# A change to a kernel

A Trainium2 kernel in raw Bass. Each change is traced through the code before it is run; then its result is given, and at the end why.

## The inputs

From the reference program:

~~~python
kernel_name = 'mk_lm_tower_d2_tok_ids1024_r4_724232'
~~~

The reference program's inputs, by name, type and shape:

~~~text
x: int32 [8, 256]
L0_tok_symbol_table: float32 [250, 256]
L0_tok_level_emb: float32 [4, 256]
L0_tok_prec_emb: float32 [7, 256]
L0_tok_scale_weights: float32 [5]
L0_tok_freq_adjust: float32 [128]
L0_tok_comb_weights: float32 [5]
L0_attn_w: float32 [256]
L0_attn_u: float32 [256]
L0_attn_mix_k: float32 [256]
L0_attn_mix_v: float32 [256]
L0_attn_mix_r: float32 [256]
L0_attn_Wk: float32 [256, 256]
L0_attn_Wv: float32 [256, 256]
L0_attn_Wr: float32 [256, 256]
L0_attn_Wo: float32 [256, 256]
L0_ffn_w1: float32 [1024, 256]
L0_ffn_conv_w: float32 [1024, 1, 3]
L0_ffn_conv_b: float32 [1024]
L0_ffn_w2: float32 [256, 1024]
L1_attn_w_attn: float32 [256, 768]
L1_attn_b_attn: float32 [768]
L1_attn_w_proj: float32 [256, 256]
L1_attn_b_proj: float32 [256]
L1_ffn_clip_x: float32 [1]
L1_ffn_clip_down: float32 [1]
L1_ffn_w_gate: float32 [704, 256]
L1_ffn_w_up: float32 [704, 256]
L1_ffn_w_down: float32 [256, 704]
~~~

## The kernel

This version passes the check below. Parts that the changes do not touch are left out, as marked.

~~~python
from contextlib import ExitStack
import numpy as np
import concourse.bass as bass
from concourse import mybir
F32, BF16, I32 = mybir.dt.float32, mybir.dt.bfloat16, mybir.dt.int32
ALU, ACT, AX = mybir.AluOpType, mybir.ActivationFunctionType, mybir.AxisListType
P = 128
B, S, D = 8, 256, 256
TT = S // P
DC = D // P
V = 250
HID, HC = 1024, 8
H, HD = 16, 16
SLOT = 32
QC = H * SLOT // P
FF, FC = 704, 6
CH = 4
NCAND = 8 * CH
ROWS = H * TT
FULL_NEWTON = 20
GROUPS = ((0, 10), (10, 16))
SUM_TOL = 2.0 ** -15
NEWTON = 4
MAGIC = 12582912.0
NEG = -1e30
EPS = 1e-5
ATTN_SCALE = 0.25
TWO_PI_HI, TWO_PI_MID, TWO_PI_LO = 6.28125, 0.0019350051879882812, 3.0199157663e-07
class Chain:
    def __init__(self, eng, sem):
        self.eng, self.sem, self.base, self.n, self.total = eng, sem, 0, 0, 0
    def enter(self, i, per, times):
        self.total += self.n
        self.base = self.total + i * per
        self.n, self.per, self.times = 0, per, times
    def leave(self):
        assert self.n == self.per, (self.n, self.per)
        self.total += self.per * self.times
        self.base, self.n = self.total, 0
    def inc(self, ins):
        ins.then_inc(self.sem, 1)
        self.n += 1
    def sync(self):
        self.eng.wait_ge(self.sem, self.base + self.n)
    def step(self, ins):
        self.inc(ins)
        self.sync()
    def sync_apart(self, scratch):
        self.sync()
        self.inc(self.eng.memset(scratch, 0.0))
DEBUG = None
def tower(nc, d, out):
    ctx = ExitStack()
    with ctx:
        def sb(name, shape, dt=F32):
            return ctx.enter_context(nc.sbuf_tensor(name, shape, dt))
        def sem(name):
            return ctx.enter_context(nc.semaphore(name))
        bank = [ctx.enter_context(nc.psum_tensor(f"bank{i}", [P, 512], F32)) for i in range(8)]
        class Arena:
            def __init__(self, tensor):
                self.tensor, self.at = tensor, 0
            def take(self, shape, dt=F32):
                n = int(np.prod(shape))
                words = n if dt == F32 else n // 2
                ap = self.tensor[:, self.at:self.at + words]
                self.at += words
                assert self.at <= self.tensor.shape[1], self.at
                if dt != F32:
                    ap = ap.bitcast(dt)
                if len(shape) > 1:
                    names = " ".join(f"d{i}" for i in range(len(shape)))
                    ap = ap.rearrange(f"p ({names}) -> p {names}", **{f"d{i}": n for i, n in enumerate(shape)})
                return ap
            def back(self, at=0):
                self.at = at
# ... lines 77 to 98 left out
        h = sb("h", [P, B * TT, D])
        h3 = sb("h3", [P, B * TT, D])
        xn4 = sb("xn4", [P, B * TT, D])
        work = sb("work", [P, 19872])
# ... lines 103 to 107 left out
        xn = sb("xn", [P, TT, D])
        early = Arena(h3[:].rearrange("p a b -> p (a b)"))
        w1f = early.take([DC, HID])
        w2f = early.take([HC, D])
# ... lines 112 to 156 left out
        wv = sb("wv", [P, DC, D])
        bqk = sb("bqk", [P, 2, QC])
        v_bias = sb("v_bias", [P, D])
        wproj = sb("wproj", [P, QC, D])
        b_proj = sb("b_proj", [P, D])
        inv_k = sb("inv_k", [P, 2, 8])
        xTg = room.take([DC, S])
        qT = room.take([QC, S])
        kT_s = room.take([QC, S])
        vA = room.take([TT, H * SLOT])
        z = room.take([H, 3 * P])
        thresholds_at = room.at
# ... lines 169 to 177 left out
        PT = room.take([4, 3 * P])
        yT = room.take([QC, S])
        flag = sb("flag", [1, 1], I32)
        sums = sb("sums", [P, B])
# ... lines 182 to 187 left out
        gusx = sb("gusx", [P, 2, FC])
        ds = sb("ds", [P, 2, DC])
        wguT = sb("wguT", [P, DC, 2 * FC * P], BF16)
        wdT = sb("wdT", [P, FC, D], BF16)
# ... lines 192 to 197 left out
        TB = 512
# ... lines 199 to 203 left out
        NTB = B * S // TB
# ... lines 205 to 229 left out
        a_r = sem("a_r")
        a_t = [sem(f"a_t{i}") for i in range(4)]
        a_e = [sem(f"a_e{i}") for i in range(5)]
        a_rw = sem("a_rw")
        a_o = sem("a_o")
        a_h = sem("a_h")
        f_sum = sem("f_sum")
        f_mean = sem("f_mean")
        f_w = sem("f_w")
        f_var = sem("f_var")
        f_rstd = sem("f_rstd")
        f_xq = sem("f_xq")
        f_xqT = sem("f_xqT")
        f_xqTs = sem("f_xqTs")
        f_dqr = sem("f_dqr")
        f_hid = [sem(f"f_hid{i}") for i in range(4)]
        f_deq = sem("f_deq")
        f_tap = sem("f_tap")
        f_conv = sem("f_conv")
        f_silu = sem("f_silu")
        f_cmax = sem("f_cmax")
        f_cmaxT = sem("f_cmaxT")
        f_s2 = sem("f_s2")
        f_s2r = sem("f_s2r")
        f_hq = sem("f_hq")
        f_o = sem("f_o")
        f_h = sem("f_h")
        g_var = sem("g_var")
        g_rstd = sem("g_rstd")
        g_xn = sem("g_xn")
        g_xT = sem("g_xT")
        g_xTs = sem("g_xTs")
        g_q = sem("g_q")
        g_k = sem("g_k")
        g_v = sem("g_v")
        g_qs = sem("g_qs")
        g_ks = sem("g_ks")
        g_vs = sem("g_vs")
        g_s = sem("g_s")
        g_z = sem("g_z")
        g_tau = sem("g_tau")
        g_p = sem("g_p")
        g_pT = sem("g_pT")
        g_pTs = sem("g_pTs")
        g_y = sem("g_y")
        g_ys = sem("g_ys")
        g_o = sem("g_o")
        g_h = sem("g_h")
        g_flag = sem("g_flag")
        newton_chain = sem("newton_chain")
        again_chain = sem("again_chain")
        w_q8 = sem("w_q8")
        w_q8T = sem("w_q8T")
        i_col = sem("i_col")
        i_row = sem("i_row")
        i_max = sem("i_max")
        i_all = sem("i_all")
        i_x = sem("i_x")
        i_xT = sem("i_xT")
        i_xTs = sem("i_xTs")
        i_g = sem("i_g")
# ... lines 291 to 299 left out
        LD_TOK, LD_W, LD_LATE = 16 * 13, 16 * 15, 16 * 2
        @block.sync
        def _(sp):
# ... lines 303 to 313 left out
            for dst, src in ((cols[:], d["cols"]), (wkvr[:], d["wkvr"]), (mask32, d["mask"]), (w1f[:], d["w1"]), (w2f[:], d["w2"]),
                             (conv[:], d["conv"]), (wdf[:], d["wd"]),
                             (clips[:], d["clips"].partition_broadcast(P)), (wqk[:], d["wqk"]), (wv[:], d["wv"]),
                             (bqk[:], d["bqk"]), (v_bias[:], d["v_bias"].partition_broadcast(P)),
                             (wproj[:], d["wproj"]), (b_proj[:], d["b_proj"].partition_broadcast(P)),
                             (inv_k[:], d["inv_k"])):
                sp.dma_start(dst, src).then_inc(ld_w, 16)
# ... lines 321 to 333 left out
        def _(pool):
            pool.memset(neg_half[:], -0.5).then_inc(ones_set, 1)
            pool.wait_ge(ones_set, 1)
            def mixer_rsqrt(b):
                pool.wait_ge(a_var, b + 1)
                pool.tensor_tensor(rstd[:], veps[:], neg_half[:], ALU.pow).then_inc(a_rstd, 1)
            def ternary_rsqrt(b):
                pool.wait_ge(f_var, b + 1)
                pool.tensor_tensor(rstd_f[:], veps_f[:], neg_half[:], ALU.pow).then_inc(f_rstd, 1)
# ... lines 343 to 346 left out
            ternary_rsqrt(B - 1)
            def attention(first):
                def rsqrt(n):
                    pool.wait_ge(g_var, n)
                    pool.tensor_tensor(rstd[:], veps[:], neg_half[:], ALU.pow).then_inc(g_rstd, 1)
                with pool.Fori(0, 2 * B) as n:
                    rsqrt(n + (2 * first + 1))
            attention(0)
            pool.wait_ge(g_flag, 1)
# ... lines 356 to 359 left out
        def _(act):
# ... lines 361 to 367 left out
            def mixer_transposed(b):
                act.wait_ge(a_xT, b + 1)
                act.activation(xT[:, :, 1:S + 1], bank[0][:].rearrange("p (c s) -> p c s", c=DC),
                               ACT.Copy).then_inc(a_xTs, 1)
            def mixer_exponentials(b):
                for j, e in enumerate((e1, e2, e3, e4)):
                    act.wait_ge(a_t[j], b + 1)
                    act.activation(e[:], e[:], ACT.Exp).then_inc(a_e[j], 1)
                act.wait_ge(a_r, b + 1)
                act.activation(er[:], bank[3][:].rearrange("p (c s) -> p c s", c=DC), ACT.Exp,
                               scale=-1.0).then_inc(a_e[4], 1)
            def ternary_transposed(b):
                act.wait_ge(f_xqT, b + 1)
                act.activation(xqT[:], bank[7][:, 0:S].bitcast(BF16).rearrange("p (c s) -> p c s", c=DC),
                               ACT.Copy).then_inc(f_xqTs, 1)
                act.activation(dq_row[:], bank[7][:, S:2 * S], ACT.Copy).then_inc(f_dqr, 1)
            def middle_tap(b):
                act.wait_ge(f_deq, b + 1)
                for m in range(HC):
                    tap = act.activation(cv[:, m, :], hidT[:, m, 1:S + 1], ACT.Identity,
                                         bias=conv[:, m, 3:4], scale=conv[:, m, 1:2])
                tap.then_inc(f_tap, 1)
            def silu(b):
                act.wait_ge(f_conv, b + 1)
                act.activation(cv[:], cv[:], ACT.Silu).then_inc(f_silu, 1)
# ... lines 393 to 403 left out
            def queries_keys(i):
                act.wait_ge(g_xT, i + 1)
                act.activation(xTg[:], bank[2][:].rearrange("p (c s) -> p c s", c=DC), ACT.Copy)\
                   .then_inc(g_xTs, 1)
                for first, ready, dst, scale, done in ((0, g_q, qT, ATTN_SCALE, g_qs), (2, g_k, kT_s, 1.0, g_ks)):
                    act.wait_ge(ready, i + 1)
                    for m in range(QC):
                        ins = act.activation(dst[:, m, :], bank[first + m // 2][:, (m % 2) * S:(m % 2 + 1) * S],
                                             ACT.Identity, bias=bqk[:, first // 2, m:m + 1], scale=scale)
                    ins.then_inc(done, 1)
            def scores(i, n):
                act.wait_ge(g_s, i * H + (n + 1))
                act.activation(z[:, n, :], bank[2 + n % 2][:, 0:3 * P], ACT.Copy).then_inc(g_z, 1)
            def weigh(i, n):
                act.wait_ge(g_tau, i * len(GROUPS) + (1 if n < GROUPS[0][1] else 2))
                if n >= 4:
                    act.wait_ge(g_pT, i * H + (n - 3))
                for t, lo, hi in ((0, 0, P), (1, P, 3 * P)):
                    ins = act.activation(weights[:, n % 4, lo:hi], z[:, n, lo:hi], ACT.Relu,
                                         bias=ntau[:, 2 * n + t:2 * n + t + 1])
                ins.then_inc(g_p, 1)
            def transposed(i, n):
                act.wait_ge(g_pT, i * H + (n + 1))
                act.activation(PT[:, n % 4, :], bank[n % 2][:, 0:3 * P], ACT.Copy).then_inc(g_pTs, 1)
            def outputs(i, m):
                act.wait_ge(g_y, i * QC + (m + 1))
                act.activation(yT[:, m, :], bank[5 + m % 2][:, 0:S], ACT.Copy).then_inc(g_ys, 1)
            def heads(i, j):
# ... lines 432 to 443 left out
                if j is not None:
                    outputs(j, QC - 1)
            def attention(first):
                queries_keys(first)
                heads(first, None)
                with act.Fori(0, B - 1) as b:
                    queries_keys(b + (first + 1))
                    heads(b + (first + 1), b + first)
                heads(None, first + B - 1)
# ... lines 453 to 458 left out
            with act.Fori(0, NTB) as tb:
                act.wait_ge(i_xT, tb + 1)
                for m in range(DC):
                    ins = act.activation(xq4T[:, m, :], bank[m][:], ACT.Identity, bias=iota[:, 3:4])
                ins.then_inc(i_xTs, 1)
                for m in range(FC):
                    act.wait_ge(i_g, tb * FC + (m + 1))
# ... lines 466 to 470 left out
        def _(pe_):
            pe_.wait_ge(ld_tok, LD_TOK)
            for c, n in enumerate((P, V - P)):
                mm = pe_.matmul(bank[0][0:n, c * D:(c + 1) * D], prec_sel[:, c * P:c * P + n], prec[:],
                                start=True, stop=True)
            mm.then_inc(prec_mm, 1)
            pe_.wait_ge(tab_ready, 1)
            pe_.wait_ge(ld_w, LD_W)
            def embedding(b):
                pe_.wait_ge(a_onehot, b + 1)
                for t in range(TT):
                    n = 0
                    for c, k in enumerate((P, V - P, 4)):
                        for part in range(3):
                            if c < 2:
                                lhs = onehot[0:k, c, t * P:(t + 1) * P]
                            else:
                                lhs = oh_lv[0:k, bass.ds(b * S + t * P, P)]
                            mm = pe_.matmul(bank[0][:, t * D:(t + 1) * D], lhs, tab[0:k, c, part, :],
                                            start=(n == 0), stop=(n == 8))
                            n += 1
                mm.then_inc(a_emb, 1)
            def mixer_transposes(b):
                pe_.wait_ge(a_xn, b + 1)
                for t in range(TT):
                    for c in range(DC):
                        mm = pe_.transpose(bank[0][:, c * S + t * P:c * S + (t + 1) * P],
                                           xn[:, t, c * P:(c + 1) * P], ident[:])
                mm.then_inc(a_xT, 1)
            def mixer_projections(b):
                pe_.wait_ge(a_mix, b + 1)
                for j, done in ((0, a_k), (1, a_v), (2, a_r)):
                    for m in range(DC):
                        for c in range(DC):
                            mm = pe_.matmul(bank[1 + j][:, m * S:(m + 1) * S],
                                            wkvr[:, j, c, m * P:(m + 1) * P], xm[:, j, c, :],
                                            start=(c == 0), stop=(c == DC - 1))
                    mm.then_inc(done, 1)
            def mixer_output(b):
                pe_.wait_ge(a_rw, b + 1)
                for t in range(TT):
                    for c in range(DC):
                        mm = pe_.matmul(bank[0][:, t * D:(t + 1) * D], rw[:, c, t * P:(t + 1) * P],
                                        wkvr[:, 3, c, :], start=(c == 0), stop=(c == DC - 1))
                mm.then_inc(a_o, 1)
            def ternary_transposes(b):
                pe_.wait_ge(f_xq, b + 1)
                xqT_ps = bank[7][:, 0:S].bitcast(BF16)
                for t in range(TT):
                    for c in range(DC):
                        pe_.transpose(xqT_ps[:, c * S + t * P:c * S + (t + 1) * P],
                                      xq[:, t, c * P:(c + 1) * P], ident16[:])
                for t in range(TT):
                    mm = pe_.transpose(bank[7][:, S + t * P:S + (t + 1) * P],
                                       dq[:, t:t + 1].broadcast_to([P, P]), ident[:])
                mm.then_inc(f_xqT, 1)
            def hidden(b):
                pe_.wait_ge(f_xqTs, b + 1)
                pe_.wait_ge(f_dqr, b + 1)
                for m in range(HC):
                    for c in range(DC):
                        mm = pe_.matmul(bank[4 + m // 2][:, (m % 2) * S:(m % 2 + 1) * S],
                                        w1q[:, c, m * P:(m + 1) * P], xqT[:, c, :],
                                        start=(c == 0), stop=(c == DC - 1))
                    if m % 2:
                        mm.then_inc(f_hid[m // 2], 1)
            def token_maxima(b):
                pe_.wait_ge(f_cmax, b + 1)
                for t in range(TT):
                    mm = pe_.transpose(bank[4][:, t * P:(t + 1) * P], cmax[:, t * P:(t + 1) * P], ident[:])
                mm.then_inc(f_cmaxT, 1)
            def token_scales(b):
                pe_.wait_ge(f_s2, b + 1)
                for t in range(TT):
                    mm = pe_.transpose(bank[5][:, t * P:(t + 1) * P],
                                       qscale[:, t:t + 1].broadcast_to([P, P]), ident[:])
                mm.then_inc(f_s2r, 1)
            def ternary_output(b):
                pe_.wait_ge(f_hq, b + 1)
                for t in range(TT):
                    for m in range(HC):
                        mm = pe_.matmul(bank[6][:, t * D:(t + 1) * D], hq[:, m, t * P:(t + 1) * P],
                                        w2q[:, m, :], start=(m == 0), stop=(m == HC - 1))
                mm.then_inc(f_o, 1)
# ... lines 555 to 558 left out
            pe_.wait_ge(f_sum, 1)
            pe_.matmul(bank[7][:, 0:2], ones[:], wsum[:, 0:2], start=True, stop=True).then_inc(f_mean, 1)
            pe_.wait_ge(f_w, 1)
            with pe_.Fori(0, B - 1) as b:
# ... lines 563 to 575 left out
            ternary_output(B - 1)
            def queries_keys(i, behind):
                pe_.wait_ge(g_xn, i + 1)
                if behind:
                    pe_.wait_ge(g_z, i * H)
                for t in range(TT):
                    for c in range(DC):
                        mm = pe_.transpose(bank[2][:, c * S + t * P:c * S + (t + 1) * P],
                                           xn[:, t, c * P:(c + 1) * P], ident[:])
                mm.then_inc(g_xT, 1)
                pe_.wait_ge(g_xTs, i + 1)
                for j, done in ((0, g_q), (1, g_k)):
                    for m in range(QC):
                        for c in range(DC):
                            mm = pe_.matmul(bank[2 * j + m // 2][:, (m % 2) * S:(m % 2 + 1) * S],
                                            wqk[:, j, c, m * P:(m + 1) * P], xTg[:, c, :],
                                            start=(c == 0), stop=(c == DC - 1))
                    mm.then_inc(done, 1)
            def scores(i, n):
                if n == 0:
                    pe_.wait_ge(g_ks, i + 1)
                if n >= 2:
                    pe_.wait_ge(g_z, i * H + (n - 1))
                r, m, o = slice(SLOT * (n % 4), SLOT * (n % 4) + HD), n // 4, bank[2 + n % 2]
                pe_.matmul(o[:, 0:P], qT[r, m, 0:P], kT_s[r, m, 0:P], start=True, stop=False,
                           skip_group_check=True)
                pe_.matmul(o[:, P:3 * P], qT[r, m, P:2 * P], kT_s[r, m, :], start=False, stop=False,
                           skip_group_check=True)
                pe_.matmul(o[:, 0:P], ident16[:], mask[:], start=False, stop=False, skip_group_check=True)
                pe_.matmul(o[:, 2 * P:3 * P], ident16[:], mask[:], start=False, stop=True,
                           skip_group_check=True).then_inc(g_s, 1)
            def transposed(j, n):
                pe_.wait_ge(g_p, j * H + (n + 1))
                if n == 0:
                    pe_.wait_ge(g_qs, j + 1)
                for k in range(3):
                    mm = pe_.transpose(bank[n % 2][:, k * P:(k + 1) * P], weights[:, n % 4, k * P:(k + 1) * P],
                                       ident[:])
                mm.then_inc(g_pT, 1)
            def values(j, n):
                m = n // 4
                if n == 0:
                    pe_.wait_ge(g_vs, j + 1)
                if n % 4 == 0 and m >= 2:
                    pe_.wait_ge(g_ys, j * QC + (m - 1))
                pe_.wait_ge(g_pTs, j * H + (n + 1))
                o, pT = bank[5 + m % 2][SLOT * (n % 4):SLOT * (n % 4 + 1), 0:S], PT[:, n % 4, :]
                pe_.matmul(o, vA[:, 0, n * SLOT:(n + 1) * SLOT], pT[:, 0:2 * P], start=True, stop=False,
                           skip_group_check=True)
                mm = pe_.matmul(o[:, P:2 * P], vA[:, 1, n * SLOT:(n + 1) * SLOT], pT[:, 2 * P:3 * P],
                                start=False, stop=True, skip_group_check=True)
                if n % 4 == 3:
                    mm.then_inc(g_y, 1)
            def projection(j):
                pe_.wait_ge(g_ys, j * QC + QC)
                for t in range(TT):
                    for m in range(QC):
                        mm = pe_.matmul(bank[4][:, t * D:(t + 1) * D], yT[:, m, t * P:(t + 1) * P],
                                        wproj[:, m, :], start=(m == 0), stop=(m == QC - 1))
                mm.then_inc(g_o, 1)
            def new_values(i):
                for t in range(TT):
                    for c in range(DC):
                        mm = pe_.matmul(bank[7][:, t * D:(t + 1) * D], xTg[:, c, t * P:(t + 1) * P],
                                        wv[:, c, :], start=(c == 0), stop=(c == DC - 1))
                mm.then_inc(g_v, 1)
            def attention(first):
                queries_keys(first, False)
                for n in range(H):
                    scores(first, n)
                new_values(first)
                with pe_.Fori(0, B - 1) as b:
                    i, j = b + (first + 1), b + first
                    queries_keys(i, True)
                    for n in range(H):
                        transposed(j, n)
                        scores(i, n)
                        if n >= 1:
                            values(j, n - 1)
                    values(j, H - 1)
                    new_values(i)
                    projection(j)
                j = first + B - 1
                for n in range(H):
                    transposed(j, n)
                    if n >= 1:
                        values(j, n - 1)
                values(j, H - 1)
                projection(j)
            attention(0)
            pe_.wait_ge(w_q8, 1)
            for c in range(DC):
                for n in range(2 * FC):
                    pe_.transpose(bank[2 * c + n // 8][:].bitcast(BF16)[:, (n % 8) * P:(n % 8 + 1) * P],
                                  guq[:, n // FC, n % FC, c * P:(c + 1) * P], ident16[:])
                for n in range(FC):
                    at = (n % 4) * D + c * P
                    pe_.transpose(bank[5 + n // 4][:].bitcast(BF16)[:, at:at + P],
                                  wdq[:, c, n * P:(n + 1) * P], ident16[:])
                mm = pe_.transpose(bank[7][:, c * P:(c + 1) * P], ds[:, 0, c:c + 1].broadcast_to([P, P]),
                                   ident[:])
            mm.then_inc(w_q8T, 1)
            pe_.wait_ge(i_col, 1)
            pe_.transpose(bank[7][0:1, 0:P], glob[:, 3:4], ident[:]).then_inc(i_row, 1)
            pe_.wait_ge(g_flag, 1)
            redo = pe_.value_load(flag[0:1, 0:1], min_val=0, max_val=1)
            with pe_.If(redo > 0):
                attention(B)
            def turn(n):
                pe_.wait_ge(i_col, n + 1)
                pe_.transpose(bank[7][0:1, 0:P], glob[:, 3:4], ident[:]).then_inc(i_row, 1)
                pe_.wait_ge(i_max, n)
                pe_.matmul(bank[7][:, P:P + 1], ones[0:1, :], glob[0:1, 1:2], start=True, stop=True)\
                   .then_inc(i_all, 1)
            turn(1)
            with pe_.Fori(0, NTB) as tb:
                pe_.wait_ge(i_x, tb + 1)
                for t in range(4):
                    for c in range(DC):
# ... lines 695 to 698 left out
                for m in range(FC):
                    if m >= 2:
                        pe_.wait_ge(i_gu, tb * FC + (m - 1))
                    for k, (first, done) in enumerate(((2, i_g), (4, i_u))):
                        for c in range(DC):
                            mm = pe_.matmul(bank[first + m % 2][:],
                                            wguT[:, c, (k * FC + m) * P:(k * FC + m + 1) * P], xq4T[:, c, :],
                                            start=(c == 0), stop=(c == DC - 1))
                        mm.then_inc(done, 1)
            turn(2)
            for tb in range(NTB):
                pe_.wait_ge(j_gq, tb + 1)
# ... lines 711 to 717 left out
        def _(dve):
# ... lines 719 to 798 left out
            def mixer_tokens(b):
                tok = tok_bc[:, bass.ds(b * S, S)]
                inc(dve.tensor_scalar(onehot[:, 0, :], tok, iota[:, 0:1], None, ALU.is_equal))
                dve.tensor_scalar(onehot[:, 1, :], tok, iota[:, 1:2], None, ALU.is_equal).then_inc(a_onehot, 1)
            def mixer_stats(b):
                hb = h[:, bass.ds(b * TT, TT), :]
                dve.wait_ge(a_emb, b + 1)
                inc(dve.tensor_tensor(hb, bank[0][:].rearrange("p (t n) -> p t n", t=TT), posn[:], ALU.add))
                c.sync_apart(waited)
                for t in range(TT):
                    inc(dve.bn_stats(stats[:, t, :], h[:, bass.ds(b * TT + t, 1), :]))
                c.sync_apart(waited)
                for t in range(TT):
                    inc(dve.bn_aggr(mv[:, t, :], stats[:, t, :]))
                sync()
                dve.tensor_scalar(veps[:], mv[:, :, 1], EPS, None, ALU.add).then_inc(a_var, 1)
            def mixer_norm(b):
                dve.wait_ge(a_rstd, b + 1)
                for t in range(TT):
                    xn_ins = dve.tensor_scalar(xn[:, t, :], h[:, bass.ds(b * TT + t, 1), :], mv[:, t, 0:1],
                                               rstd[:, t:t + 1], ALU.subtract, ALU.mult)
                xn_ins.then_inc(a_xn, 1)
            def mixer_mix(b):
                dve.wait_ge(a_xTs, b + 1)
                step(dve.tensor_tensor(xd[:], xT[:, :, 1:S + 1], xT[:, :, 0:S], ALU.subtract))
                for j in (0, 1, 2):
                    for m in range(DC):
                        mix = dve.scalar_tensor_tensor(xm[:, j, m, :], xd[:, m, :], cols[:, 2 + j, m:m + 1],
                                                       xT[:, m, 0:S], ALU.mult, ALU.add)
                mix.then_inc(a_mix, 1)
# ... lines 829 to 850 left out
            def mixer_sums(b):
                dve.wait_ge(a_v, b + 1)
                dve.wait_ge(a_e[1], b + 1)
                step(dve.tensor_tensor(n2[:], e2[:], vT, ALU.mult))
                dve.wait_ge(a_e[0], b + 1)
                for m in range(DC):
                    inc(dve.tensor_tensor_scan(p_s[:, m, 1:S + 1], e1[:, m, :], n2[:, m, :], 0.0,
                                               ALU.mult, ALU.add))
                    inc(dve.tensor_tensor_scan(q_s[:, m, 1:S + 1], e1[:, m, :], e2[:, m, :], 0.0,
                                               ALU.mult, ALU.add))
                sync()
# ... lines 862 to 874 left out
            def mixer_residual(b):
                hb = h[:, bass.ds(b * TT, TT), :]
                dve.wait_ge(a_o, b + 1)
                inc(dve.tensor_tensor(hb, hb, bank[0][:].rearrange("p (t n) -> p t n", t=TT), ALU.add))
            def ternary_stats(b):
                sync()
                inc(dve.memset(wait_scratch[:, 14:15], 0.0))
                for t in range(TT):
                    inc(dve.bn_stats(stats_f[:, t, :], h[:, bass.ds(b * TT + t, 1), :]))
                c.sync_apart(wait_scratch[:, 14:15])
                for t in range(TT):
                    inc(dve.bn_aggr(mv_f[:, t, :], stats_f[:, t, :]))
                sync()
                dve.tensor_scalar(veps_f[:], mv_f[:, :, 1], EPS, None, ALU.add).then_inc(f_var, 1)
            def ternary_quantise(b):
                dve.wait_ge(f_rstd, b + 1)
                for t in range(TT):
                    inc(dve.tensor_scalar(xn_f[:, t, :], h[:, bass.ds(b * TT + t, 1), :], mv_f[:, t, 0:1],
                                          rstd_f[:, t:t + 1], ALU.subtract, ALU.mult))
                sync()
                step(dve.tensor_reduce(amax[:], xn_f[:], AX.X, ALU.max, apply_absolute_value=True))
                step(dve.tensor_scalar(amax[:], amax[:], 1e-5, None, ALU.max))
                inc(dve.tensor_scalar(dq[:], amax[:], wsum[:, 6:7], None, ALU.mult))
# ... lines 898 to 905 left out
            def hidden_scaled(b):
                dve.wait_ge(f_dqr, b + 1)
                for g in range(4):
                    dve.wait_ge(f_hid[g], b + 1)
                    deq = dve.tensor_tensor(hidT[:, 2 * g:2 * g + 2, 1:S + 1],
                                            bank[4 + g][:].rearrange("p (c s) -> p c s", c=2),
                                            dq_row[:].unsqueeze(1).broadcast_to([P, 2, S]), ALU.mult)
                deq.then_inc(f_deq, 1)
            def outer_taps(b):
                dve.wait_ge(f_deq, b + 1)
                dve.wait_ge(f_tap, b + 1)
                for m in range(HC):
                    inc(dve.scalar_tensor_tensor(cv[:, m, :], hidT[:, m, 0:S], conv[:, m, 0:1], cv[:, m, :],
                                                 ALU.mult, ALU.add))
                sync()
                for m in range(HC):
                    tap = dve.scalar_tensor_tensor(cv[:, m, :], hidT[:, m, 2:S + 2], conv[:, m, 2:3],
                                                   cv[:, m, :], ALU.mult, ALU.add)
                tap.then_inc(f_conv, 1)
            def hidden_maxima(b):
                dve.wait_ge(f_silu, b + 1)
                dve.tensor_reduce(cmax[:], cv[:].rearrange("p m s -> p s m"), AX.X, ALU.max,
                                  apply_absolute_value=True).then_inc(f_cmax, 1)
            def hidden_scales(b):
                dve.wait_ge(f_cmaxT, b + 1)
                step(dve.tensor_reduce(amax[:], bank[4][:, 0:S].rearrange("p (t s) -> p t s", t=TT), AX.X,
                                       ALU.max))
                step(dve.tensor_scalar(amax[:], amax[:], 1e-5, 1.0 / 127.0, ALU.max, ALU.mult))
                dve.reciprocal(qscale[:], amax[:]).then_inc(f_s2, 1)
                inc(dve.tensor_scalar(dq[:], amax[:], wsum[:, 3:4], None, ALU.mult))
            def hidden_quantise(b):
                dve.wait_ge(f_s2r, b + 1)
                step(dve.tensor_tensor(cv[:], cv[:], bank[5][:, 0:S].unsqueeze(1).broadcast_to([P, HC, S]),
                                       ALU.mult))
                step(dve.tensor_scalar(cv[:], cv[:], MAGIC, None, ALU.add))
                dve.tensor_scalar(hq[:], cv[:], MAGIC, 127.0, ALU.subtract, ALU.min).then_inc(f_hq, 1)
            def ternary_residual(b):
                dve.wait_ge(f_o, b + 1)
                for t in range(TT):
                    ht = h[:, bass.ds(b * TT + t, 1), :]
                    last = dve.scalar_tensor_tensor(ht, bank[6][:, t * D:(t + 1) * D], dq[:, t:t + 1], ht,
                                                    ALU.mult, ALU.add)
                last.then_inc(f_h, 1)
# ... lines 949 to 955 left out
            mixer_residual(0)
            dve.tensor_reduce(wsum[:, 0:1], w1f[:], AX.XY, ALU.add, apply_absolute_value=True)
            dve.tensor_reduce(wsum[:, 1:2], w2f[:], AX.XY, ALU.add,
                              apply_absolute_value=True).then_inc(f_sum, 1)
            dve.wait_ge(f_mean, 1)
            step(dve.tensor_scalar(wsum[:, 2:4], bank[7][:, 0:2], 1.0 / (HID * D), 1e-5, ALU.mult, ALU.max))
# ... lines 962 to 968 left out
            PER_AF = 54
# ... lines 970 to 990 left out
            hidden_scaled(B - 1)
            outer_taps(B - 1)
            hidden_maxima(B - 1)
            hidden_scales(B - 1)
            hidden_quantise(B - 1)
            ternary_residual(B - 1)
            inc(dve.tensor_scalar(bqk[:, 0, :], bqk[:, 0, :], ATTN_SCALE, None, ALU.mult))
            inc(dve.memset(vA, 0.0))
            sync()
            inc(dve.memset(vA.rearrange("p t (h n) -> p t h n", h=H)[:, :, :, HD], 1.0))
            inc(dve.tensor_copy(crow, inv_k[:, 0:1, :].broadcast_to([P, ROWS, 8])))
            inc(dve.tensor_copy(creset, inv_k[:, 1:2, :].broadcast_to([P, ROWS, 8])))
            ready = dve.memset(amax4[:], 0.0)
            inc(ready)
            sync()
            flat = lambda ap: ap.rearrange("p a b -> p (a b)")
            def norm(c, src, dst, b, n):
                inc, sync = c.inc, c.sync
                for t in range(TT):
                    inc(dve.bn_stats(stats[:, t, :], src[:, bass.ds(b * TT + t, 1), :]))
                c.sync_apart(waited)
                for t in range(TT):
                    inc(dve.bn_aggr(mv[:, t, :], stats[:, t, :]))
                sync()
                dve.tensor_scalar(veps[:], mv[:, :, 1], EPS, None, ALU.add).then_inc(g_var, 1)
                dve.wait_ge(g_rstd, n)
                for t in range(TT):
                    ins = dve.tensor_scalar(dst(t), src[:, bass.ds(b * TT + t, 1), :], mv[:, t, 0:1],
                                            rstd[:, t:t + 1], ALU.subtract, ALU.mult)
                return ins
            PER_G = 14 + len(GROUPS) * (7 + 7 * NEWTON)
            newton = Chain(dve, newton_chain)
            def full_rows(group, b, times):
                count = group[1] - group[0]
                with dve.Fori(0, FULL_NEWTON) as k:
                    with dve.Fori(0, count) as turn:
                        n = turn + group[0]
                        newton.enter((b * FULL_NEWTON + k) * count + turn, 13, times * FULL_NEWTON * count)
                        for t, lo, hi in ((0, 0, P), (1, P, 3 * P)):
                            zt = z[:, bass.ds(n, 1), lo:hi].rearrange("p a s -> p (a s)")
                            above, over_it = (flat(cdiff[:, v])[:, 0:hi - lo] for v in range(2))
                            tr = tau[:, bass.ds(2 * n + t, 1)]
                            newton.inc(dve.tensor_scalar(above, zt, tr, tr, ALU.max, ALU.subtract))
                            newton.step(dve.tensor_scalar(over_it, zt, tr, None, ALU.is_gt))
                            dve.tensor_reduce(tstep[:, 0, t:t + 1], above, AX.X, ALU.add)
                            newton.step(dve.tensor_reduce(tstep[:, 1, t:t + 1], over_it, AX.X, ALU.add))
                            newton.step(dve.reciprocal(tstep[:, 2, t:t + 1], tstep[:, 1, t:t + 1]))
                            newton.step(dve.scalar_tensor_tensor(tstep[:, 0, t:t + 1], tstep[:, 0, t:t + 1], 1.0,
                                                                 tstep[:, 2, t:t + 1], ALU.subtract, ALU.mult))
                            newton.step(dve.tensor_tensor(tr, tr, tstep[:, 0, t:t + 1], ALU.add))
                        newton.inc(dve.memset(waited, 0.0))
                        newton.leave()
            def candidates(i, hd):
                if hd % 2 == 0:
                    dve.wait_ge(g_z, i * H + (hd + 2))
                    dve.memset(wait_scratch[:, hd // 2 + 1:hd // 2 + 2], 0.0)
                for t, part in ((0, z[:, hd, 0:P]), (1, z[:, hd, P:3 * P])):
                    strided = part.rearrange("p (k c) -> p c k", c=CH)
                    for j in range(CH):
                        mx = dve.max(cand[:, 2 * hd + t, 8 * j:8 * j + 8], strided[:, j, :])
                return mx
            def group_tau(c, group, general, turn, turns):
                step, inc, sync = c.step, c.inc, c.sync
                rows = slice(TT * group[0], TT * group[1])
                cd, cs, tr = cand[:, rows], csum[:, rows], tau[:, rows]
                diff, ts = cdiff[:, :, rows], tstep[:, :, rows]
                parts = cd.rearrange("p r (c k) -> p r k c", c=CH)
                inc(dve.tensor_reduce(cs, parts, AX.X, ALU.add))
                inc(dve.tensor_reduce(ts[:, 0, :], parts[:, :, 0, :], AX.X, ALU.max))
                sync()
                step(dve.tensor_tensor_scan(flat(cs), flat(creset[:, rows]), flat(cs), 0.0, ALU.mult, ALU.add))
                step(dve.scalar_tensor_tensor(cs, cs, 1.0, crow[:, rows], ALU.subtract, ALU.mult))
                step(dve.tensor_reduce(tr, cs, AX.X, ALU.max))
                step(dve.scalar_tensor_tensor(tr, ts[:, 0, :], 1.0, tr, ALU.subtract, ALU.max))
                for _ in range(NEWTON):
                    step(dve.tensor_tensor(diff[:, 0], cd, tr.unsqueeze(2).broadcast_to(list(cd.shape)),
                                           ALU.subtract))
                    inc(dve.tensor_scalar(diff[:, 1], diff[:, 0], 0.0, None, ALU.is_gt))
                    step(dve.tensor_scalar(diff[:, 0], diff[:, 0], 0.0, None, ALU.max))
                    step(dve.tensor_reduce(ts[:, 0:2, :], diff, AX.X, ALU.add))
                    step(dve.reciprocal(ts[:, 2, :], ts[:, 1, :]))
                    step(dve.scalar_tensor_tensor(ts[:, 0, :], ts[:, 0, :], 1.0, ts[:, 2, :],
                                                  ALU.subtract, ALU.mult))
                    step(dve.tensor_tensor(tr, tr, ts[:, 0, :], ALU.add))
                if general:
                    c.sync_apart(waited)
                    full_rows(group, turn, turns)
                dve.tensor_scalar(ntau[:, rows], tr, -1.0, None, ALU.mult).then_inc(g_tau, 1)
            def thresholds(c, b, i, n, general, turn, turns):
                step, inc, sync = c.step, c.inc, c.sync
                hb = h[:, bass.ds(b * TT, TT), :]
                dve.wait_ge(g_xT, i + 1)
                inc(dve.tensor_tensor(h3[:, bass.ds(b * TT, TT), :], hb,
                                      b_proj[:].unsqueeze(1).broadcast_to([P, TT, D]), ALU.add))
                if n is not None:
                    norm(c, h, lambda t: xn[:, t, :], b + 1, n).then_inc(g_xn, 1)
                for group in GROUPS:
                    for hd in range(*group):
                        mx = candidates(i, hd)
                    inc(mx)
                    sync()
                    group_tau(c, group, general, turn, turns)
            def keep_values(i):
                dve.wait_ge(g_v, i + 1)
                for t in range(TT):
                    ins = dve.tensor_tensor(vA[:, t, :].rearrange("p (h n) -> p h n", h=H)[:, :, 0:HD],
                                            bank[7][:, t * D:(t + 1) * D].rearrange("p (h n) -> p h n", h=H),
                                            v_bias[:].rearrange("p (h n) -> p h n", h=H), ALU.add)
                ins.then_inc(g_vs, 1)
            def residual(c, b, i, n):
                dve.wait_ge(g_ys, i * QC + QC)
                dve.tensor_reduce(sums[:, bass.ds(b, 1)], yT, AX.XY, ALU.max)
                dve.wait_ge(g_o, i + 1)
                hb = h3[:, bass.ds(b * TT, TT), :]
                c.step(dve.tensor_tensor(hb, hb, bank[4][:].rearrange("p (t n) -> p t n", t=TT), ALU.add))
                c.sync_apart(waited)
                c.inc(norm(c, h3, lambda t: xn4[:, bass.ds(b * TT + t, 1), :], b, n))
                c.sync()
                dve.tensor_reduce(amax4[:, bass.ds(b, 1)], xn4[:, bass.ds(b * TT, TT), :], AX.XY, ALU.max,
                                  apply_absolute_value=True).then_inc(g_h, 1)
            def int8_weights():
                dve.wait_ge(ld_late, LD_LATE)
                for k in range(2):
                    inc(dve.tensor_reduce(gus[:, k], wguf[k], AX.X, ALU.max, apply_absolute_value=True))
                step(dve.tensor_reduce(ds[:, 0, :], wdf[:], AX.X, ALU.max, apply_absolute_value=True))
                for scale, inverse in ((gus[:], guinv[:]), (ds[:, 0, :], ds[:, 1, :])):
                    step(dve.tensor_scalar(scale, scale, 1e-30, 1.0 / 127.0, ALU.max, ALU.mult))
                    step(dve.reciprocal(inverse, scale))
                for k in range(2):
                    for n in range(FC):
                        inc(dve.tensor_scalar(wguf[k][:, n, :], wguf[k][:, n, :], guinv[:, k, n:n + 1],
                                              MAGIC, ALU.mult, ALU.add))
                for m in range(DC):
                    inc(dve.tensor_scalar(wdf[:, m, :], wdf[:, m, :], ds[:, 1, m:m + 1], MAGIC,
                                          ALU.mult, ALU.add))
                sync()
                for k in range(2):
                    dve.tensor_scalar(guq[:, k], wguf[k], MAGIC, 127.0, ALU.subtract, ALU.min)
                dve.tensor_scalar(wdq, wdf[:], MAGIC, 127.0, ALU.subtract, ALU.min).then_inc(w_q8, 1)
            def attention(c, first, general):
                norm(c, h, lambda t: xn[:, t, :], 0, 2 * first + 1).then_inc(g_xn, 1)
                thresholds(c, 0, first, 2 * first + 2, general, 0, 1)
                keep_values(first)
                turns = B - 2
                with dve.Fori(0, turns) as b:
                    c.enter(b, PER_G + (len(GROUPS) if general else 0), turns)
                    thresholds(c, b + 1, b + (first + 1), 2 * b + (2 * first + 3), general, b, turns)
                    residual(c, b, b + first, 2 * b + (2 * first + 4))
                    keep_values(b + (first + 1))
                    c.leave()
                thresholds(c, B - 1, first + B - 1, None, general, 0, 1)
                residual(c, B - 2, first + B - 2, 2 * first + 2 * B - 1)
                keep_values(first + B - 1)
                if not general:
                    int8_weights()
                residual(c, B - 1, first + B - 1, 2 * first + 2 * B)
            attention(c, 0, False)
            dve.wait_ge(w_q8T, 1)
            for m in range(DC):
                inc(dve.tensor_copy(wguT[:, m, 0:8 * P], bank[2 * m][:].bitcast(BF16)))
                inc(dve.tensor_copy(wguT[:, m, 8 * P:12 * P], bank[2 * m + 1][:, 0:2 * P].bitcast(BF16)))
            inc(dve.tensor_copy(wdT[:, 0:4, :].rearrange("p a b -> p (a b)"), bank[5][:].bitcast(BF16)))
            inc(dve.tensor_copy(wdT[:, 4:6, :].rearrange("p a b -> p (a b)"), bank[6][:, 0:D].bitcast(BF16)))
            inc(dve.tensor_copy(ds_row[:], bank[7][:, 0:D]))
            sync()
            step(dve.tensor_reduce(glob[:, 0:1], sums[:], AX.X, ALU.max))
            dve.tensor_tensor(glob[:, 3:4], glob[:, 0:1], iota[:, 2:3], ALU.mult).then_inc(i_col, 1)
            dve.wait_ge(i_row, 1)
            step(dve.tensor_reduce(glob[0:1, 1:2], bank[7][0:1, 0:P], AX.X, ALU.max))
            dve.tensor_scalar(flag[:], glob[0:1, 1:2], 1.0 + SUM_TOL, None, ALU.is_gt).then_inc(g_flag, 1)
            dve.wait_ge(g_flag, 1)
            redo = dve.value_load(flag[0:1, 0:1], min_val=0, max_val=1)
            again = Chain(dve, again_chain)
            with dve.If(redo > 0):
                attention(again, B, True)
            dve.wait_ge(clip_exp, 1)
            dve.wait_ge(g_h, B)
            step(dve.tensor_scalar(clips[:], clips[:], 1.0, None, ALU.add))
            step(dve.reciprocal(clips[:], clips[:]))
            step(dve.tensor_scalar(clips[:], clips[:], 1.0 / 127.0, None, ALU.mult))
            def everywhere(n, src):
                step(dve.tensor_reduce(glob[:, 0:1], src, AX.X, ALU.max))
                dve.tensor_copy(glob[:, 3:4], glob[:, 0:1]).then_inc(i_col, 1)
                dve.wait_ge(i_row, n + 1)
                dve.tensor_reduce(glob[0:1, 1:2], bank[7][0:1, 0:P], AX.X, ALU.max).then_inc(i_max, 1)
                dve.wait_ge(i_all, n)
                step(dve.tensor_copy(glob[:, 2:3], bank[7][:, P:P + 1]))
# ... lines 1178 to 1181 left out
            PER_I = 2
            with dve.Fori(0, NTB) as tb:
                c.enter(tb, PER_I, NTB)
                step(dve.tensor_scalar(xr, xn4[:, bass.ds(tb * 4, 4), :], glob[:, 5:6], 127.0, ALU.mult, ALU.min))
                dve.tensor_scalar(xr, xr, -128.0, MAGIC, ALU.max, ALU.add).then_inc(i_x, 1)
                for m in range(FC):
                    dve.wait_ge(i_u, tb * FC + (m + 1))
                    dve.wait_ge(i_sg, tb * FC + (m + 1))
                    dve.scalar_tensor_tensor(gated[:, m, bass.ds(tb * TB, TB)], bank[4 + m % 2][:],
                                             gusx[:, 1, m:m + 1], sg[:, m % 2, :], ALU.mult, ALU.mult)\
                       .then_inc(i_gu, 1)
                dve.wait_ge(i_gu, tb * FC + FC)
                inc(dve.tensor_reduce(amax4[:, bass.ds(tb, 1)], gated[:, :, bass.ds(tb * TB, TB)], AX.XY, ALU.max,
                                      apply_absolute_value=True))
                c.leave()
            sync()
# ... lines 1198 to 1201 left out
            def unload(tb):
                dve.wait_ge(j_o, tb + 1)
                if tb >= 2:
                    dve.wait_ge(stored[tb % 2], 16 * (tb // 2))
                ob = outb[:, tb % 2]
                for k in range(2):
                    inc(dve.tensor_tensor(ob[:, 2 * k:2 * k + 2, :],
                                          bank[2 * (tb % 2) + k][:].rearrange("p (t n) -> p t n", t=2),
                                          ds_row[:].unsqueeze(1).broadcast_to([P, 2, D]), ALU.mult))
                sync()
                dve.tensor_tensor(ob, ob, h3[:, 4 * tb:4 * tb + 4, :], ALU.add).then_inc(j_out, 1)
            for tb in range(NTB):
                gt = gated[:, :, tb * TB:(tb + 1) * TB]
# ... lines 1215 to 1222 left out
def _chunks(a, n=P):
    return np.ascontiguousarray(a.reshape(-1, n, a.shape[-1]).transpose(1, 0, 2))
def _constants():
# ... lines 1226 to 1238 left out
    iota[:, 1] = np.arange(P) + P
    iota[HD::SLOT, 2] = 1.0
    iota[:, 3] = -MAGIC
    inv_k = np.zeros((P, 2, 8), np.float32)
# ... lines 1243 to 1251 left out
def _padded(a, axis, n=SLOT):
    a = np.moveaxis(a, axis, -1)
    out = np.zeros(a.shape[:-1] + (H, n), a.dtype)
    out[..., :HD] = a.reshape(a.shape[:-1] + (H, HD))
    return np.moveaxis(out.reshape(a.shape[:-1] + (H * n,)), -1, axis)
def _layout_late(i):
# ... lines 1258 to 1262 left out
    return {
        "wqk": np.stack([_chunks(a) for a in parts], 1), "wv": _chunks(np.ascontiguousarray(w[:, 2 * D:])),
        "bqk": np.stack([b.reshape(QC, P).T for b in (bq, bk)], 1),
        "v_bias": bias[2 * D:], "wproj": _chunks(_padded(i["L1_attn_w_proj"], 0)), "b_proj": i["L1_attn_b_proj"],
        "wgu": np.stack([_chunks(rows(i["L1_ffn_" + n])) for n in ("w_gate", "w_up")], 1),
        "wd": _chunks(np.concatenate([down, np.zeros((D, FC * P - FF), down.dtype)], 1)),
# ... lines 1269 to 1284 left out
def kernel(**inputs):
    import concourse.bacc as _bacc
    from concourse.bass_utils import run_bass_kernel_spmd as _run
    host = {k: np.asarray(v) for k, v in inputs.items()}
    nc = _bacc.Bacc("TRN2", target_bir_lowering=False, num_devices=1)
    arrays, d = {}, {}
    for name, a in {**_layout(host), **_constants()}.items():
        a = np.ascontiguousarray(a)
        arrays[f"in_{name}"] = a
        d[name] = nc.dram_tensor(f"in_{name}", a.shape, mybir.dt.from_np(a.dtype), kind="ExternalInput").ap()
    out = nc.dram_tensor("out_0", (B, S, D), F32, kind="ExternalOutput").ap()
# ... lines 1296 to 1299 left out
~~~

## The check

Each version is built for the chip and then run in the instruction-level simulator with its race detector on. The run must end, and the outputs must be finite and agree with the reference within bounds. A version can fail by a data race, a semaphore race, a deadlock, NaN or inf, wrong values, a read of memory that it has not written, or a refusal by the build. The simulator fills memory that was never written with NaN and refuses most reads of bytes that still belong to an earlier tile.

## Change 1, to the kernel above

~~~diff
--- before.py
+++ after.py
@@ -641,19 +641,20 @@
                 mm.then_inc(g_v, 1)
             def attention(first):
                 queries_keys(first, False)
+                new_values(first)
                 for n in range(H):
                     scores(first, n)
-                new_values(first)
                 with pe_.Fori(0, B - 1) as b:
                     i, j = b + (first + 1), b + first
                     queries_keys(i, True)
+                    new_values(i)
                     for n in range(H):
                         transposed(j, n)
                         scores(i, n)
                         if n >= 1:
                             values(j, n - 1)
                     values(j, H - 1)
-                    new_values(i)
+                    pe_.wait_ge(g_tau, i * len(GROUPS) + 1)
                     projection(j)
                 j = first + B - 1
                 for n in range(H):
@@ -661,6 +662,7 @@
                     if n >= 1:
                         values(j, n - 1)
                 values(j, H - 1)
+                pe_.wait_ge(g_h, j)
                 projection(j)
             attention(0)
             pe_.wait_ge(w_q8, 1)
@@ -1076,7 +1078,16 @@
                     c.sync_apart(waited)
                     full_rows(group, turn, turns)
                 dve.tensor_scalar(ntau[:, rows], tr, -1.0, None, ALU.mult).then_inc(g_tau, 1)
-            def thresholds(c, b, i, n, general, turn, turns):
+            def keep_values(i, behind):
+                dve.wait_ge(g_v, i + 1)
+                if behind:
+                    dve.wait_ge(g_y, i * QC)
+                for t in range(TT):
+                    ins = dve.tensor_tensor(vA[:, t, :].rearrange("p (h n) -> p h n", h=H)[:, :, 0:HD],
+                                            bank[7][:, t * D:(t + 1) * D].rearrange("p (h n) -> p h n", h=H),
+                                            v_bias[:].rearrange("p (h n) -> p h n", h=H), ALU.add)
+                ins.then_inc(g_vs, 1)
+            def thresholds(c, b, i, n, behind, general, turn, turns):
                 step, inc, sync = c.step, c.inc, c.sync
                 hb = h[:, bass.ds(b * TT, TT), :]
                 dve.wait_ge(g_xT, i + 1)
@@ -1088,15 +1099,10 @@
                     for hd in range(*group):
                         mx = candidates(i, hd)
                     inc(mx)
+                    if group[1] == H:
+                        keep_values(i, behind)
                     sync()
                     group_tau(c, group, general, turn, turns)
-            def keep_values(i):
-                dve.wait_ge(g_v, i + 1)
-                for t in range(TT):
-                    ins = dve.tensor_tensor(vA[:, t, :].rearrange("p (h n) -> p h n", h=H)[:, :, 0:HD],
-                                            bank[7][:, t * D:(t + 1) * D].rearrange("p (h n) -> p h n", h=H),
-                                            v_bias[:].rearrange("p (h n) -> p h n", h=H), ALU.add)
-                ins.then_inc(g_vs, 1)
             def residual(c, b, i, n):
                 dve.wait_ge(g_ys, i * QC + QC)
                 dve.tensor_reduce(sums[:, bass.ds(b, 1)], yT, AX.XY, ALU.max)
@@ -1129,18 +1135,15 @@
                 dve.tensor_scalar(wdq, wdf[:], MAGIC, 127.0, ALU.subtract, ALU.min).then_inc(w_q8, 1)
             def attention(c, first, general):
                 norm(c, h, lambda t: xn[:, t, :], 0, 2 * first + 1).then_inc(g_xn, 1)
-                thresholds(c, 0, first, 2 * first + 2, general, 0, 1)
-                keep_values(first)
+                thresholds(c, 0, first, 2 * first + 2, False, general, 0, 1)
                 turns = B - 2
                 with dve.Fori(0, turns) as b:
                     c.enter(b, PER_G + (len(GROUPS) if general else 0), turns)
-                    thresholds(c, b + 1, b + (first + 1), 2 * b + (2 * first + 3), general, b, turns)
+                    thresholds(c, b + 1, b + (first + 1), 2 * b + (2 * first + 3), True, general, b, turns)
                     residual(c, b, b + first, 2 * b + (2 * first + 4))
-                    keep_values(b + (first + 1))
                     c.leave()
-                thresholds(c, B - 1, first + B - 1, None, general, 0, 1)
+                thresholds(c, B - 1, first + B - 1, None, True, general, 0, 1)
                 residual(c, B - 2, first + B - 2, 2 * first + 2 * B - 1)
-                keep_values(first + B - 1)
                 if not general:
                     int8_weights()
                 residual(c, B - 1, first + B - 1, 2 * first + 2 * B)
~~~

### Trace

1. The diff, hunk by hunk.
   - PE `attention`: `new_values(first)` moves ahead of the 16 `scores`; `new_values(i)` moves to right after `queries_keys(i, True)`. It reads `xTg` and `wv`, writes `bank[7]`, and increments `g_v`.
   - PE loop end: `pe_.wait_ge(g_tau, i * len(GROUPS) + 1)` is added before `projection(j)` (bank 4).
   - PE tail: `pe_.wait_ge(g_h, j)` is added before the last `projection(j)`.
   - DVE `keep_values(i, behind)`: moves above `thresholds` and gains `wait_ge(g_y, i * QC)`. It reads `bank[7]` and `v_bias`, writes `vA`, and increments `g_vs`.
   - DVE `thresholds`: gains `behind`, and calls `keep_values` in the second group, between `inc(mx)` and `sync()`.
   - DVE `attention`: the three separate `keep_values` calls go. They stood after `thresholds(first)`, after `residual` in the loop, and after `residual(B-2)`.

2. Sizes. H = 16, QC = 16*32/128 = 4, GROUPS = (0,10),(10,16), B = 8, and `first` = 0 in the first pass. `g_z` gains 16 per batch, `g_tau` 2, `g_y` and `g_ys` 4, and `g_v`, `g_vs`, `g_o`, `g_h` 1 each. `keep_values` makes no chain increment, so `PER_G` still matches the count that `leave` asserts.

3. First trip: does the first `new_values(0)` find its operands and its bank free? `queries_keys(0, False)` waits `g_xTs >= 1`, so `xTg` holds batch 0. The earlier bank 7 contents (the `f_xqT` transposes) were copied by ScalarE before `f_xqTs` and `f_dqr`, for which `hidden` waits. DVE took the `f_mean` columns before `f_w`. This place closes.

4. Is `xTg` still safe against its next writer? ScalarE rewrites `xTg` for i+1 after `g_xT >= i + 2`. The transposes that raise it are issued after `new_values(i)` on TensorE, and the Trainium skill's TensorE page says MATMULs start and complete in program order. `new_values(i)` has therefore finished reading. Closed.

5. Bank 7 in the loop, b = 0: i = 1, j = 0. PE's path to the write `bank[7][:, t * D:(t + 1) * D]` of `new_values(1)` is:
   - `pe_.wait_ge(g_xn, i + 1)`, value 2;
   - `pe_.wait_ge(g_z, i * H)`, value 16;
   - `pe_.wait_ge(g_xTs, i + 1)`, value 2;
   - the q and k matmuls, then `new_values(1)` at once.

   The reader of the old contents is `keep_values(0)` on DVE, which reads `bank[7]` and then raises `g_vs` to 1. Does any of the three waits imply that read is over?
   - `g_xn = 2` comes from `norm(c, h, ..., b + 1, n).then_inc(g_xn, 1)` in `thresholds(0)`. It stands before the candidates of either group, hence before `keep_values(0)`.
   - `g_z = 16` comes from ScalarE's `scores(0, 15)`, which waits only for `g_s`. It says nothing about DVE.
   - `g_xTs = 2` comes from ScalarE's `queries_keys(1)`, which waits for `g_xT`, raised by PE.

   None covers it. The first PE wait that does is `pe_.wait_ge(g_vs, j + 1)` in `values(0, 0)`, at n = 1 of the loop, after `new_values(1)`.

6. How did the earlier order cover this? There `new_values(i)` came after `values(j, H - 1)`, hence after `g_vs >= j + 1`, so `keep_values(j)` had read the bank. The move drops that edge.

   In time, DVE runs group 0's candidates, the whole `group_tau` of group 0 with its Newton steps, then heads 10 to 15, then `keep_values(0)`. PE needs only heads 0 to 15 copied, and those copies do not wait for tau. So DVE can easily be late, and the PE write may land before or during the read. The Trainium skill says engines on one bank and quadrant must be kept apart by a semaphore.

7. Middle trip, b = 3: i = 4, j = 3. Does the new `g_tau` wait repair it from the previous trip? In trip b = 2, i was 3, so PE waited `g_tau >= 7`, which is group 0 of `thresholds(3)`. `keep_values(3)` runs only in the second group, after that increment, so `g_tau = 7` does not include it. The last trip, i = 7, has the same gap: `g_tau >= 13` precedes `keep_values(6)`. Parts of ScalarE's `heads` are left out, but the printed `scores` and `queries_keys` that raise `g_z` and `g_xTs` carry no such wait. The race on bank 7 stands.

8. `vA`: `keep_values(i)` overwrites what `values(j, n)` reads. `dve.wait_ge(g_y, i * QC)` with i = 1 is 4, raised by heads 3, 7, 11 and 15 of batch 0. With in-order matmul completion, every read of `vA` is over. Closed.

9. Bank 4: `projection(j)` against DVE's `residual(j-1)` read. `g_tau >= 2i + 1` is raised in `thresholds(i)`, one DVE trip after `residual(j-1)`, whose bank-4 read is followed by `c.step`. For the tail, j = 7 and `g_h >= 7` means `residual(6)` has ended. Both close.

10. `yT`: `residual(j-1)` reads it in `dve.tensor_reduce(sums[...], yT, ...)`, and ScalarE `outputs(j, 0)` overwrites `yT[:, 0, :]` after `g_y >= 4j + 1`. Formerly `keep_values(j)` came after `residual(j-1)`, so `g_vs >= j + 1` ordered the two. Now `keep_values(j)` lies inside `thresholds(j)`, ahead of `residual(j-1)`.

    For j = 1, `values(1, 3)` needs `g_vs >= 2`, `g_p` of head 3 (which needs `g_tau >= 3`) and `g_pTs`, all available before `residual(0)`. The new `g_tau` wait sits after these values. So the printed code leaves a second unordered pair.

11. Can the new waits cycle? DVE in `thresholds(1)` waits `g_y >= 4`. PE's `values(0, ...)` need `g_vs >= 1` and `g_tau` up to 2, all from `thresholds(0)`. PE then waits `g_tau >= 3`, raised by group 0 of `thresholds(1)` before DVE reaches the `g_y` wait. `residual(0)` then waits `g_o >= 1`, which follows. At the tail, `g_h >= 7` needs `g_o >= 7` from the loop's `projection(6)`. No cycle appears.

12. Weighing. Operands are unchanged and legal, and nothing points to a refusal or a hang. The first fault met is bank 7 at b = 0: `new_values(1)` writes while `keep_values(0)` may not have read, with no wait between. The `yT` pair comes later. Wrong values could follow, but the race detector is expected to stop first. The forecast is a data race on bank 7.

Verdict before the run: it fails with a data race (chance of passing: 4 in 100).

### Result

The version failed with a data race.

~~~text
PsumBankConflict: PSUM bank conflict (core 0): DVE READ(bank7) and the earlier PE WRITE(bank7) both use PSUM bank 7, partitions 0-31, and nothing orders them: the earlier instruction is PE instruction #755 and engine DVE is only synchronized with PE instructions through #731.
Prior Instruction I-1407 :  PE Matmult out=[dt.float32@bank7_set+256:[[512, 128], [1, 256]]] in=[dt.float32@wv_set+256:[[512, 128], [1, 256]], dt.float32@work_set+384:[[19872, 128], [1, 128]]] start_tensor_calc=False stop_tensor_calc=True tile_size=(128, 128) tile_position=(0, 0)  update:S[g_v]++1
Current Instruction I-3377 : DVE TensorTensor wait:S[g_v]>=1 out=[dt.float32@work_set+2560:[[19872, 128], [32, 16], [1, 16]]] in=[dt.float32@bank7_set:[[512, 128], [1, 256]], dt.float32@v_bias_set:[[256, 128], [1, 256]]] op=AluOpType.add 
~~~

## Trying a fix

Step 5 found this fault: `new_values(1)` ends at PE #755, 24 instructions (4 + 16 + 4) past #731, the last score matmul of batch 0. DVE's `g_v>=1` belongs to `keep_values(0)`. A `g_vs` wait must precede `new_values(i)`. Step 10's `yT` pair needs its own wait, on `g_h`.

~~~diff
--- before.py
+++ after.py
@@ -427,4 +427,6 @@
                 act.activation(PT[:, n % 4, :], bank[n % 2][:, 0:3 * P], ACT.Copy).then_inc(g_pTs, 1)
             def outputs(i, m):
+                if m == 0:
+                    act.wait_ge(g_h, i)
                 act.wait_ge(g_y, i * QC + (m + 1))
                 act.activation(yT[:, m, :], bank[5 + m % 2][:, 0:S], ACT.Copy).then_inc(g_ys, 1)
@@ -648,4 +650,5 @@
                     i, j = b + (first + 1), b + first
                     queries_keys(i, True)
+                    pe_.wait_ge(g_vs, i)
                     new_values(i)
                     for n in range(H):
~~~

`g_vs >= i` means `keep_values(i - 1)` has read bank 7; its inputs come from the previous PE trip, so no cycle forms. `g_h >= i` puts the `yT` rewrite after `residual(i - 1)`, which needs only `g_ys` and `g_o` of batch i - 1 from ScalarE and PE. Both counts also fit the second pass. The left-out lines of `heads` likely call `outputs` with the batch index; a hidden dependence there is the main risk, a small one. Chance of passing: 88 in 100.

The patched version passed the check.

The run confirms that the two added waits together pass, with no deadlock in the executed pass; no run tested the `g_h` wait alone, and the patched version was not run on a chip. The patch cures the bank 7 fault, but `new_values(i)` and all behind it on PE now wait for `keep_values(i - 1)`. "which needs only `g_ys` and `g_o`" is too narrow: DVE first finishes `thresholds(i)`, with its `g_z`, `g_v` and `g_y` waits.

## Why change 1 failed

The rule that decides is that two engines on one PSUM bank and quadrant need an order, read or write alike. It stands in the message and in the Trainium skill's PSUM page. Before the change, `new_values(i)` stood after `values(j, H - 1)`, behind `pe_.wait_ge(g_vs, j + 1)`, which protected the read. A chip would be harmed too: an overlap raises `PSUM_COLLISION`, and a late read takes batch 1's values (not run).

The trace in hindsight. Steps 5 and 6 decided it, with the right pair and the right missing edge. The result settles the bank 7 doubt at b = 0; the race at step 7's later trips was not shown by a run. Step 3 says "DVE took the `f_mean` columns before `f_w`"; the `f_w` increment is in left-out lines. Step 5 leans on `heads`, partly left out, but the message confirms that PE got that far.

Step 10's second pair on `yT` follows from the printed code, but part of ScalarE's `heads`, which calls `outputs`, is left out, and no run reported the pair. The patched version orders it with `act.wait_ge(g_h, i)` ahead of the first rewrite of `yT`. `g_h` rises at the end of `residual`, so this waits for more than the read of `yT`.

To carry over. When a PSUM producer is moved earlier in a software-pipelined loop, check which wait told it that the previous trip's reader had finished with that bank, and whether any wait still ahead of it carries that edge.
